# A change to a kernel

A Trainium2 kernel in raw Bass. Each change is traced through the code before it is run; then its result is given, and at the end why.

## The inputs

From the reference program:

~~~python
kernel_name = 'mk_decoder_preln_d1_seqx_r4_3c2e36'
~~~

The reference program's inputs, by name, type and shape:

~~~text
x: float32 [8, 256, 512]
ctx_2048: float32 [8, 256, 512]
mask_BxSx4224_bf0: bool [8, 256, 1056]
L0_attn_w_qkv: float32 [512, 1536]
L0_attn_w_out: float32 [512, 512]
L0_xattn_wq: float32 [512, 512]
L0_xattn_wk: float32 [512, 512]
L0_xattn_wv: float32 [512, 512]
L0_xattn_wo: float32 [512, 512]
L0_ffn_wg: float32 [512, 8]
L0_ffn_W: float32 [8, 512, 512]
L0_ffn_b: float32 [8, 512]
~~~

## The kernel

This version passes the check below. Parts that the changes do not touch are left out, as marked.

~~~python
import math
from contextlib import ExitStack
import concourse.bass as bass
from concourse import mybir
F32 = mybir.dt.float32
F32R = mybir.dt.float32r
BF16 = mybir.dt.bfloat16
F16 = mybir.dt.float16
I32 = mybir.dt.int32
U32 = mybir.dt.uint32
ALU = mybir.AluOpType
ACT = mybir.ActivationFunctionType
AX = mybir.AxisListType
P = 128
B, S, D = 8, 256, 512
DC = D // P
TB = S // P
NT = B * TB
H, HD = 16, 32
HG = P // HD
G = H // HG
E = 8
STAGED = 3
# ... lines 24 to 28 left out
    return bass.AP(tensor=ap.tensor, offset=ap.offset + offset, ap=[list(ap.ap[0])] + dims)
def wait(engine, semaphore, value):
    if not isinstance(value, int) or value > 0:
        engine.wait_ge(semaphore, value)
# ... lines 33 to 35 left out
def three_pass(pe_matmul, out, lhs, rhs, first=True, last=True, before_low=None):
# ... lines 37 to 49 left out
def self_attention(nc, ident, x, w_qkv, w_out, x1, xin, xr, xn, x1_out, x1_last_out, stage, stage_in, next_weights,
                   ctx, ctx_t, experts):
    scale = float(HD) ** -0.5
    LN_UNIT = 15.0 * math.log(2.0)
    NPROB, NPT = HG, 2 * HG
    with ExitStack() as cx:
        sb = lambda n, s, d=F32: cx.enter_context(nc.sbuf_tensor(n, s, d))
        ps = lambda n, s: cx.enter_context(nc.psum_tensor(n, s, F32))
        sem = lambda n: cx.enter_context(nc.semaphore(n))
# ... lines 59 to 84 left out
        consts, tick, tick_sp, tick_pool = sem("a_consts"), sem("a_tick"), sem("a_tick_sp"), sem("a_tick_pool")
# ... lines 86 to 89 left out
        job_done, job_hi, job_ev = sem("a_job_done"), sem("a_job_hi"), sem("a_job_ev")
# ... lines 91 to 99 left out
        SLOTS = {0: ["q2"], 1: ["k2"], 2: ["q3"], 3: ["k3"], 4: ["u0"], 5: ["u1"], 6: ["w0"], 7: ["w1"], 8: ["X0", "X1"],
                 10: ["y0"], 11: ["y1"], 12: ["q0"], 13: ["k0"], 14: ["q1"], 15: ["k1"]}
        NEXT, LATE = ("X0", "X1", "q0", "k0", "q1", "k1"), ("y0", "y1")
        ORDER = [j for s in sorted(SLOTS) for j in SLOTS[s]]
        PROLOGUE = [j for j in ORDER if j in NEXT]
        JOBS, HI_JOBS = len(ORDER), len(ORDER) - len(LATE)
        BANK = {j: i % 3 if i < JOBS - 1 else 1 for i, j in enumerate(ORDER)}
        HI_LAG, LO_LAG, DMA_LAG, RINV_LAG, WIDE_LAG, AV_LAG, R_LAG, ON_LAG, OT_HI_LAG, OT_LAG = 1, 2, 2, 2, 3, 7, 7, 8, 9, 10
        LO_JOB_LAG, PARTS_LAG = 1, {"u": 2, "w": 4}
        PASSES = ((0, 0), (1, 0), (0, 1), (1, 1), (2, 0))
# ... lines 110 to 152 left out
        def number(j, n):
            return [i for i in ORDER if has(i, n)].index(j)
# ... lines 155 to 160 left out
        def hi_at(j, n):
            if isinstance(n, int) and n < 0:
                return PROLOGUE.index(j)
            order = [i for i in ORDER if has(i, n) and i not in LATE]
# ... lines 165 to 167 left out
        def last_in_bank(j, n):
            first = isinstance(n, int) and n < 0
            here = PROLOGUE if first else [i for i in ORDER if has(i, n)]
            before = [i for i in here[:here.index(j)] if BANK[i] == BANK[j]]
# ... lines 172 to 179 left out
        def jobs_before(slot, lag, n):
            before = slot - lag
# ... lines 182 to 279 left out
        def _(pool):
# ... lines 281 to 291 left out
            def v_lower_parts(j, n):
                i, half, before = int(j[1]), v_half(j), v_at(j, n)
# ... lines 294 to 313 left out
            def slot(n, h):
# ... lines 315 to 327 left out
                if g is not None:
                    before = groups_before(h, WIDE_LAG, n)
# ... lines 330 to 363 left out
        CONSTS = 5
        @block.scalar
        def _(act):
# ... lines 367 to 377 left out
            def evac(j, n):
                last = n if j in NEXT else n - 1
# ... lines 380 to 393 left out
            def slot(n, h):
                e = head_at(h, 0, n)
                if e is not None:
                    g, j = divmod(e, HG)
                    act.wait_ge(shift_done, n * H + h + 1)
                    for q, cols in ((0, slice(0, P)), (1, slice(P, 3 * P))):
                        a = nc.scalar.activation(prob[:, e % NPROB, cols], prob[:, e % NPROB, cols], ACT.Exp, scale=-1.0,
                                                 bias=shift[:, e, q:q + 1], accum_out=rsum[:, g, q, j:j + 1])
# ... lines 402 to 424 left out
                if g is not None:
                    before = groups_before(h, R_LAG, n)
# ... lines 427 to 438 left out
        def _(pe):
            def job(j, n):
# ... lines 441 to 453 left out
                if last_in_bank(j, n):
                    pe.wait_ge(job_ev, job_at(*last_in_bank(j, n)) + 1)
# ... lines 456 to 458 left out
                elif crossed(j, n):
                    kind, i = crossed(j, n)[0], int(crossed(j, n)[1])
                    toks = slice(i * P, (i + 1) * P)
                    wait_next_split(pe, 3 * DC if kind == "v" else "qk".index(kind) * DC + i + 1)
# ... lines 463 to 487 left out
            def scores(g, n):
                pe.wait_ge(job_ev, job_at(f"k{g}", n - 1 if f"k{g}" in NEXT else n) + 1)
                wait(pe, mx_done, n * H + g * HG)
                pe.sem_inc(tick_pe, 1)
                products = ((0, 0), (0, 1), (1, 0))
# ... lines 493 to 501 left out
            def values(g, h, n):
                before, of = groups_before(h, AV_LAG, n), n if h >= AV_LAG else n - 1
                first_use = {0: "u1", G // 2: "w1"}.get(g)
                if first_use:
                    pe.wait_ge(v_mid_done, v_at(first_use, of) + 1)
                wait(pe, on_done, before)
                for j in range(HG):
                    pe.wait_ge(pt_in[j], before * 16 + 16)
                pe.sem_inc(tick_pe, 1)
                last = PASSES[-1]
                for a, z in PASSES:
                    if first_use and a == 2:
                        pe.wait_ge(v_done, v_at(first_use, of) + 1)
                    for k, seen, blocks in ((0, slice(0, S), slice(0, 2)), (1, slice(P, S), slice(2, 3))):
                        for j in range(HG):
                            at = (g * HG + j) * HD
                            m = nc.tensor.matmul(o_ps[j * HD:(j + 1) * HD, 0, seen], v_part[a][:, k, at:at + HD],
                                                 pt[:, (g * HG + j) % NPT, 3 * z + blocks.start:3 * z + blocks.stop, :]
                                                 .rearrange("p b s -> p (b s)"),
                                                 start=(a, z, k) == (0, 0, 0), stop=(a, z, k) == (*last, 1))
                m.then_inc(av_done, 1)
                pe.wait_ge(wide_done, before + 1)
                for q in range(TB):
                    m = nc.tensor.matmul(o_ps[:, 1, q * P:(q + 1) * P],
                                         rinv_wide[g % 2][:, q, :, :].rearrange("p j d -> p (j d)"), ident[:],
                                         start=True, stop=True)
                m.then_inc(r_done, 1)
            pe.wait_ge(consts, CONSTS)
# ... lines 530 to 550 left out
        def _(dve):
            def norm_stats(k, t):
                if t == 0:
# ... lines 554 to 557 left out
                    dve.sem_inc(tick, 1)
                nc.vector.bn_stats(stats[:, t, :], xin[:, t, :]).then_inc(ln_dve, 1)
            def norm_sums(k):
                for t in range(TB):
                    dve.wait_ge(ln_dve, k * 5 + 1 + t)
                    dve.sem_inc(tick, 1)
                    nc.vector.bn_aggr(mv[:, t, :], stats[:, t, :]).then_inc(ln_dve, 1)
                dve.wait_ge(ln_dve, k * 5 + 4)
                nc.vector.tensor_scalar(veps[:], mv[:, :, 1], EPS, None, ALU.add).then_inc(ln_dve, 1)
            def norm_apply(k, t):
                dve.wait_ge(ln_rstd, k + 1)
                nc.vector.tensor_scalar(xn[:, t, :], xin[:, t, :], mv[:, t, 0:1], rstd[:, t:t + 1],
                                        ALU.subtract, ALU.mult).then_inc(xn_ready, 1)
            def split_lo(piece):
                dve.wait_ge(w_split_hi, PIECES.index(piece) + 1)
                hi, lo, src = w_piece(piece)
                nc.vector.tensor_tensor(lo, src, hi.bitcast(F32), ALU.subtract).then_inc(w_split, 1)
            def evac(j, n):
                if j in LATE:
# ... lines 577 to 579 left out
                    nc.vector.tensor_tensor(rows, bank(j)[:, :], rows, ALU.add).then_inc(job_ev, 1)
                    return
                dve.wait_ge(job_hi, hi_at(j, n) + 1)
                if j[0] in "uw" and not crossed(j, n):
                    wait(dve, v_done, v_at(j, n) - 3)
                hi, lo, src = parts_of(j, n)
                hi = hi.bitcast(F32) if hi.dtype == F32R else hi
                nc.vector.tensor_tensor(lo, src, hi, ALU.subtract).then_inc(job_ev, 1)
# ... lines 588 to 592 left out
            dve.wait_ge(consts, CONSTS)
# ... lines 594 to 597 left out
            def slot(n, h):
                s = head_at(h, 0, n)
                if s is not None:
                    dve.wait_ge(s_done, n * H + (s // HG + 1) * HG)
                    wait(dve, p_done, n * H + h - NPROB + 1)
                    dve.sem_inc(tick, 1)
                    for q, cols in ((0, slice(0, P)), (1, slice(P, 3 * P))):
                        m = nc.vector.tensor_tensor_reduce(
                            out=prob[:, s % NPROB, cols], in0=s_ps[s % HG][:, q, 0:P * (q + 1)],
                            in1=mask[:, P * (1 - q):], scale=-scale, scalar=BIG, op0=ALU.add, op1=ALU.min,
                            accum_out=nmax[:, s, q:q + 1])
# ... lines 609 to 620 left out
                if g is not None:
                    dve.wait_ge(rs_done, groups_before(h, ON_LAG, n) + 1)
                    nc.vector.tensor_tensor(o_sb[g % 2][:], o_ps[:, 0, :], o_sb[g % 2][:], ALU.mult).then_inc(on_done, 1)
                g = group_at(h, RINV_LAG, n)
                if g is not None:
                    before = groups_before(h, RINV_LAG, n)
                    dve.wait_ge(ex_done, before * HG + HG)
# ... lines 628 to 650 left out
class Routing:
# ... lines 652 to 654 left out
    def __init__(self, nc, cx):
        sb = lambda n, s, d=F32: cx.enter_context(nc.sbuf_tensor("r_" + n, s, d))
        sem = lambda n: cx.enter_context(nc.semaphore("r_" + n))
        self.table = nc.dram_tensor("slots", [self.ROWS, 2], I32).ap()
        self.logits = sb("logits", [P, TB, E])
# ... lines 660 to 663 left out
        self.before, self.ones = sb("before", [P, P], BF16), sb("ones", [P, P], BF16)
# ... lines 665 to 669 left out
        self.consts, self.token_done, self.entries_in = sem("consts"), sem("token_done"), sem("entries_in")
# ... lines 671 to 673 left out
    CONSTS = 8
    def constants(self, nc, pool):
        nc.gpsimd.memset(self.before[:], 1.0).then_inc(self.consts, 1)
        nc.gpsimd.memset(self.ones[:], 1.0).then_inc(self.consts, 1)
        nc.gpsimd.iota(self.rank_i[:], pattern=[[-1, E]], base=E, channel_multiplier=0).then_inc(self.consts, 1)
        nc.gpsimd.iota(self.next_i[:], pattern=[[self.SLOTS_OF, E]], base=0, channel_multiplier=0).then_inc(self.consts, 1)
        nc.gpsimd.iota(self.entry[:, :, 0], pattern=[[P, TB]], base=0, channel_multiplier=1).then_inc(self.token_done, 1)
        pool.wait_ge(self.consts, 4)
        pool.wait_ge(self.token_done, 1)
        nc.gpsimd.tensor_copy(self.rank[:], self.rank_i[:]).then_inc(self.consts, 1)
        nc.gpsimd.tensor_copy(self.next[:], self.next_i[:]).then_inc(self.consts, 1)
        nc.gpsimd.tensor_copy(self.token[:], self.entry[:, :, 0]).then_inc(self.consts, 1)
        nc.gpsimd.affine_select(out=self.before[:], in_=self.before[:], compare_op=ALU.is_gt, fill=0.0, base=0,
                                pattern=[[1, P]], channel_multiplier=-1).then_inc(self.consts, 1)
    def choose(self, nc, dve, n):
        done = n * self.STEPS
        over_e = lambda t: free_ap(t, 0, [[1, TB], [0, E]])
        nc.vector.tensor_reduce(self.lmax[:], self.logits[:], AX.X, ALU.max).then_inc(self.step, 1)
        dve.wait_ge(self.step, done + 1)
        nc.vector.tensor_tensor(self.diff[:], self.logits[:], over_e(self.lmax[:]), ALU.subtract).then_inc(self.diff_done, 1)
        nc.vector.tensor_tensor(self.eq[:], self.logits[:], over_e(self.lmax[:]), ALU.is_equal).then_inc(self.step, 1)
# ... lines 695 to 701 left out
    def gates(self, nc, dve, n):
        dve.wait_ge(self.ex_done, n + 1)
        nc.vector.tensor_reduce(self.gsum[:], self.ex[:], AX.X, ALU.add).then_inc(self.gsum_done, 1)
# ... lines 705 to 720 left out
    def place_tokens(self, nc, dve, n):
        done = n * self.STEPS
        dve.wait_ge(self.ranks_done, n + 1)
        nc.vector.tensor_tensor(self.place[:], self.ranks_ps[:, 0:TB, :], free_ap(self.next[:], 0, [[0, TB], [1, E]]),
                                ALU.add).then_inc(self.step, 1)
        dve.wait_ge(self.step, done + 5)
        nc.vector.tensor_tensor(self.place[:], self.place[:], self.onehot[:], ALU.mult).then_inc(self.step, 1)
        nc.vector.tensor_tensor(self.next[:], self.next[:], self.ranks_ps[:, TB, :], ALU.add).then_inc(self.step, 1)
        dve.wait_ge(self.step, done + 7)
        nc.vector.tensor_reduce(self.slot[:], self.place[:], AX.X, ALU.add).then_inc(self.step, 1)
# ... lines 731 to 733 left out
    def store_entries(self, nc, pool, tick, n):
        pool.wait_ge(self.gate_done, n + 1)
        pool.wait_ge(self.slot_done, n + 1)
        pool.sem_inc(tick, 1)
# ... lines 738 to 740 left out
    def next_tokens(self, nc, pool, tick, n):
        pool.wait_ge(self.entries_in, (n + 1) * 16 * TB)
        pool.sem_inc(tick, 1)
        nc.gpsimd.tensor_scalar(self.token[:], self.token[:], float(S), None, ALU.add).then_inc(self.consts, 1)
        pool.wait_ge(self.consts, n + self.CONSTS + 1)
        pool.sem_inc(tick, 1)
        nc.gpsimd.tensor_copy(self.entry[:, :, 0], self.token[:]).then_inc(self.token_done, 1)
class Blocks:
    COUNT = NT + E - 1
    AHEAD, LOOK = 4, 3
    RX = 6
    KNOWN = -(-((B - 1) * S - E * (P - 1)) // P)
    REST = COUNT + LOOK - KNOWN
    CONSTS = 9
    def __init__(self, nc, cx, x2n, stage):
        sb = lambda n, s, d=F32: cx.enter_context(nc.sbuf_tensor("k_" + n, s, d))
        sem = lambda n: cx.enter_context(nc.semaphore("k_" + n))
        self.x2n, self.stage = x2n, stage
        columns = self.COUNT + self.LOOK
# ... lines 760 to 762 left out
        self.first_i, self.first = sb("first_i", [P, E], I32), sb("first", [P, E])
        self.number, self.over = sb("number", [P, E]), sb("over", [P, E, NT])
        self.blocks, self.cum, self.end = sb("blocks", [P, E]), sb("cum", [P, E, E]), sb("end", [P, E])
# ... lines 766 to 771 left out
        self.consts, self.step = sem("consts"), sem("step")
# ... lines 773 to 776 left out
    def constants(self, nc, pool):
        columns = self.COUNT + self.LOOK
        nc.gpsimd.memset(self.upto[:], 1.0).then_inc(self.consts, 1)
        nc.gpsimd.memset(self.reach[:], 0.0).then_inc(self.consts, 1)
        nc.gpsimd.iota(self.full_i[:], pattern=[[P, NT]], base=0, channel_multiplier=0).then_inc(self.consts, 1)
        nc.gpsimd.iota(self.block_i[:], pattern=[[1, columns]], base=0, channel_multiplier=0).then_inc(self.consts, 1)
        nc.gpsimd.iota(self.first_i[:], pattern=[[Routing.SLOTS_OF, E]], base=0, channel_multiplier=0)\
            .then_inc(self.consts, 1)
        pool.wait_ge(self.consts, 5)
        nc.gpsimd.affine_select(out=self.upto[:], in_=self.upto[:], compare_op=ALU.is_ge, fill=0.0, base=0,
                                pattern=[[1, E], [-1, E]], channel_multiplier=0).then_inc(self.consts, 1)
        nc.gpsimd.tensor_copy(self.full[:], self.full_i[:]).then_inc(self.consts, 1)
        nc.gpsimd.tensor_copy(self.block_no[:], self.block_i[:]).then_inc(self.consts, 1)
        nc.gpsimd.tensor_copy(self.first[:], self.first_i[:]).then_inc(self.consts, 1)
# ... lines 791 to 818 left out
    def known_blocks(self, nc, dve, routing):
        then = lambda instruction: self.then(dve, instruction)
        dve.wait_ge(self.consts, self.CONSTS)
# ... lines 822 to 845 left out
    def entries(self, sp, table, i, k):
# ... lines 847 to 852 left out
        sp.dma_start(place, table[bass.ds(row, P), :]).then_inc(self.tab_in[k % self.RX], 16)
    def rows(self, k, columns):
        place, part = divmod(k % self.RX, self.RX // STAGED)
# ... lines 856 to 858 left out
    def gather(self, pool, tick, k, batches):
        pool.sem_inc(tick, 1)
# ... lines 861 to 863 left out
    def first_gather(self, nc, pool, tick, experts, k):
# ... lines 865 to 869 left out
        self.gather(pool, tick, k, B - 1)
class ExpertWeights:
    BUFFER = (0, 1, 0, 1, 2, 3, 4, 2)
    def __init__(self, nc, cx, stage, xin, xn):
        sb = lambda n: cx.enter_context(nc.sbuf_tensor(n, [P, DC, E * D], F32R))
        sem = lambda n: cx.enter_context(nc.semaphore("e_" + n))
        self.hi, self.lo = sb("w_hi"), sb("w_lo")
        self.stage, self.rows = [[t[:]] for t in stage], [xin[:], xn[:]]
        self.hi_done, self.split = sem("hi_done"), sem("split")
        self.loaded = [sem(f"in{i}") for i in range(max(self.BUFFER) + 1)]
    def add_stages(self, bias_sb):
        self.stage += [[bias_sb[:, 0:DC * D].rearrange("p (c n) -> p c n", c=DC)], self.rows]
# ... lines 882 to 885 left out
    def parts(self, e):
        parts = self.stage[self.BUFFER[e]]
        size = DC // len(parts)
        return [(part, slice(i * size, (i + 1) * size)) for i, part in enumerate(parts)]
    def load(self, sp, w, e):
        if self.earlier(e):
            self.wait_split(sp, self.earlier(e)[-1])
        for part, chunks in self.parts(e):
            sp.dma_start(part, w[e][chunks.start * P:chunks.stop * P, :].rearrange("(c p) n -> p c n", p=P))\
                .then_inc(self.loaded[self.BUFFER[e]], 16)
    def high(self, nc, act, e):
        loads = sum(len(self.parts(i)) for i in self.earlier(e) + [e])
        act.wait_ge(self.loaded[self.BUFFER[e]], 16 * loads)
        for part, chunks in self.parts(e):
            m = nc.scalar.copy(self.place(e)[0][:, chunks, :], part)
        m.then_inc(self.hi_done, 1)
    def low(self, engine, e, pieces=range(DC)):
# ... lines 903 to 906 left out
        for c in pieces:
            part, chunks = next(p for p in self.parts(e) if c in range(p[1].start, p[1].stop))
            engine.tensor_tensor(lo[:, c, :], part[:, c - chunks.start, :], hi[:, c, :].bitcast(F32), ALU.subtract)\
                .then_inc(self.split, 1)
    def wait_split(self, engine, e):
# ... lines 912 to 918 stand in the diff
    KEYS = 2 * S
    KC = KEYS // P
    with ExitStack() as cx:
        sb = lambda n, s, d=F32: cx.enter_context(nc.sbuf_tensor("b_" + n, s, d))
        sem = lambda n: cx.enter_context(nc.semaphore("b_" + n))
        wo_raw = bias_sb[:, 0:DC * D].rearrange("p (c n) -> p c n", c=DC)
        views = cross_views(experts)
        wt_hi, wt_lo = ({n: views[n][part] for n in CROSS_PLACES} for part in range(2))
# ... lines 927 to 932 stand in the diff
        assert TB * D + DC * S == DC * D
        stats, mv = sb("stats", [P, 2, TB, 6]), sb("mv", [P, 2, TB, 2])
        veps, rstd = sb("veps", [P, 2, TB]), sb("rstd", [P, 2, TB])
        expo = sb("expo", [P, TB])
        smax, nmax, rsum, rinv = sb("smax", [P, TB]), sb("nmax", [P, TB]), sb("rsum", [P, TB]), sb("rinv", [P, TB])
        prob = sb("prob", [P, TB, KEYS])
        flat = prob[:].rearrange("p q k -> p (q k)")
        assert KC == DC and KEYS == D and 2 * S == D
        xt3 = flat.rearrange("p (c n) -> p c n", c=DC)
        unused = flat[:, 0:Routing.ROWS // P * 2].bitcast(I32).rearrange("p (k c) -> p k c", c=2)
        assert Routing.ROWS % P == 0
        ring = [cx.enter_context(nc.psum_tensor(f"b_bank{i}", [P, D], F32)) for i in range(RING)]
        wo_in = sem("wo_in")
        wg_in, x_in, xr_in, c_in, ct_in = (sem(n) for n in ("wg_in", "x_in", "xr_in", "c_in", "ct_in"))
        x2_out, xn3_out = x2n_out
        consts, unused_done, init_in = sem("consts"), sem("unused_done"), sem("init_in")
        tick, tick_pool = sem("tick"), sem("tick_pool")
        ln_dve, ln_rstd, xn_ready = sem("ln_dve"), sem("ln_rstd"), sem("xn_ready")
        ln3_dve, ln3_rstd, xn3_ready = sem("ln3_dve"), sem("ln3_rstd"), sem("xn3_ready")
        job_done, job_hi, job_ev = sem("job_done"), sem("job_hi"), sem("job_ev")
        c_hi, c_split = sem("c_hi"), sem("c_split")
# ... lines 954 to 961 stand in the diff
        def order(n):
            return ORDER if not isinstance(n, int) or n < B - 1 else LAST
        def count(j, n, kind):
            return n * len(kind(ORDER)) + kind(order(n)).index(j)
        done_at = lambda j, n: count(j, n, list) + 1
        ev_at = lambda j, n: count(j, n, ev_jobs) + 1
        hi_at = lambda j, n: count(j, n, hi_jobs) + 1
        def has_routing(n):
# ... lines 970 to 977 stand in the diff
            chunked = b[:, :].rearrange("p (c n) -> p c n", c=DC)
            if order(n) is LAST and j[0] == "p":
                return pt_hi[:, :, toks], pt_lo[:, :, toks], chunked
            if order(n) is LAST and j[0] == "o":
                return last_ot_hi[:, i, :], last_ot_lo[:, i, :], b[:, 0:S]
# ... lines 983 to 989 left out
        last_ot_hi, last_ot_lo = ((t[:].rearrange("p k n -> p (k n)")).rearrange("p (c n) -> p c n", c=DC)
                                  for t in (products.xt_hi, products.xt_lo))
        products.take(ring, (xr[:, 0, :], xr[:, 1, :], prob[:, 0, :]))
        block = cx.enter_context(nc.Block())
        @block.sync
        def _(sp):
            chunks = lambda t: t.rearrange("(c p) n -> p c n", p=P)
            channels = lambda b: ctx_t[b * D:(b + 1) * D, :] if isinstance(b, int) else ctx_t[bass.ds(b * D, D), :]
            half = E * D // 2
            def load_bias(i):
                sp.dma_start(bias_sb[:, i * half:(i + 1) * half],
                             bass.AP(tensor=bias.tensor, offset=bias.offset + i * half, ap=[[0, P], [1, half]]))\
                    .then_inc(bias_in, 16)
# ... lines 1003 to 1006 left out
            sp.dma_start(wo_raw, chunks(wo)).then_inc(wo_in, 16)
            sp.dma_start(cin, batch_rows(ctx, 1)).then_inc(c_in, 16)
            sp.wait_ge(x1_out, 16 * (B - 1))
            sp.dma_start(xin[:], batch_rows(x1, 2)).then_inc(x_in, 16)
            sp.wait_ge(x1_last_out, 16)
            sp.dma_start(xr[:], batch_rows(x1, 0)).then_inc(xr_in, 16)
            sp.dma_start(wg_sb[:], chunks(wg)).then_inc(wg_in, 16)
# ... lines 1014 to 1021 stand in the diff
                        sp.wait_ge(xn_ready, n * TB)
                        sp.dma_start(xin[:], batch_rows(x1, n + 2)).then_inc(x_in, 16)
                    sp.wait_ge(ct_split, n + 1)
                    load_ctx_t(n + 2)
                    sp.wait_ge(c_split, n + 1)
                    sp.dma_start(cin, batch_rows(ctx, n + 2)).then_inc(c_in, 16)
                sp.wait_ge(job_ev, ev_at("y1", n))
                sp.dma_start(batch_rows(x2n[:, 0:D], n), x2_sb[:]).then_inc(x2_out, 16)
                if more:
                    sp.dma_start(xr[:], batch_rows(x1, n + 1)).then_inc(xr_in, 16)
                sp.wait_ge(xn3_ready, (n + 1) * TB)
                sp.dma_start(batch_rows(x2n[:, D:], n), xn3_sb[:]).then_inc(xn3_out, 16)
            batch(0, True, True)
            with sp.Fori(1, B - 2) as n:
                batch(n, True, True)
            sp.wait_ge(ct_split, B - 1)
            sp.wait_ge(c_split, B - 1)
            for e in (4, 2):
                experts.load(sp, w, e)
# ... lines 1041 to 1048 stand in the diff
                blocks.entries(sp, routing.table, 0, k)
            experts.wait_split(sp, 5)
            load_bias(0)
            batch(B - 1, False, False)
            products.sync(sp)
        @block.gpsimd
        def _(pool):
            nc.gpsimd.memset(expo[:], -0.5).then_inc(consts, 1)
            pool.wait_ge(consts, 1)
# ... lines 1058 to 1060 left out
            def rstd_ln3(k):
                pool.wait_ge(ln3_dve, k * 5 + 5)
                nc.gpsimd.tensor_tensor(rstd[:, 1, :], veps[:, 1, :], expo[:], ALU.pow).then_inc(ln3_rstd, 1)
            nc.gpsimd.memset(unused, 0).then_inc(unused_done, 1)
            pool.wait_ge(unused_done, 1)
            nc.gpsimd.iota(unused[:, :, 0], pattern=[[1, Routing.ROWS // P]], base=B * S,
                           channel_multiplier=Routing.ROWS // P).then_inc(unused_done, 1)
# ... lines 1068 to 1072 left out
            blocks.constants(nc, pool)
# ... lines 1074 to 1087 left out
            routing.store_entries(nc, pool, tick_pool, B - 2)
            routing.next_tokens(nc, pool, tick_pool, B - 2)
            for stored in x2n_out:
                pool.wait_ge(stored, 16 * (B - 1))
            def rstd_tile(t):
# ... lines 1093 to 1102 stand in the diff
        def _(act):
            def hi_part(j, n):
                act.wait_ge(job_done, done_at(j, n))
                hi, _, src = parts_of(j, n)
                nc.scalar.copy(hi, src).then_inc(job_hi, 1)
# ... lines 1108 to 1113 left out
            def batch(n):
                for j in order(n):
                    if j[0] == "s":
                        q = int(j[1])
                        act.wait_ge(mx_done, n * TB + q + 1)
                        nc.scalar.activation(prob[:, q, :], bank(j, n)[:, :], ACT.Exp, scale=scale,
                                             bias=nmax[:, q:q + 1], accum_out=rsum[:, q:q + 1]).then_inc(ex_done, 1)
                    if j == "s1" and order(n) is ORDER:
                        ctx_t_hi(n + 1)
                    if j in hi_jobs(order(n)):
                        hi_part(j, n)
                    for e in FREE.get((j, n), ()) if isinstance(n, int) else ():
                        experts.high(nc, act, e)
                    if j == route_after(n) and order(n) is ORDER and has_routing(n):
                        routing.exponentials(nc, act, n - 1)
                    if j == "o3" and order(n) is ORDER:
# ... lines 1130 to 1135 left out
            routing.exponentials(nc, act, B - 2)
            batch(B - 1)
            act.wait_ge(job_done, done_at("y1", B - 1))
            experts.high(nc, act, 7)
            products.act(act)
# ... lines 1141 to 1155 stand in the diff
                    pe.wait_ge(job_ev, ev_at(last, of))
            def job(j, n):
                wait_bank(j, n)
                b, i = bank(j, n), int(j[-1])
                toks = slice(i * P, (i + 1) * P)
                rows = slice(i * P, (i + 1) * P)
                chunks = range(DC)
                if j[0] in "XY":
                    if j == "X0":
                        wait(pe, xn_ready, n * TB)
                    if j[0] == "Y":
                        pe.wait_ge(xn3_ready, n * TB + i + 1)
                    src = {"X": xn, "Y": xn3_sb}[j[0]]
                    for c in chunks:
                        m = nc.tensor.transpose(b[:, c * P:(c + 1) * P], src[:, i, c * P:(c + 1) * P], ident[:])
                elif j[0] in "qk":
                    if j == "q0":
                        pe.wait_ge(job_ev, ev_at("X1", n))
# ... lines 1174 to 1176 left out
                elif j[0] == "v":
# ... lines 1178 to 1180 left out
                elif j[0] == "s":
                    if i == 0 and not (isinstance(n, int) and n == 0):
                        pe.wait_ge(job_ev, ev_at("k3", n - 1))
# ... lines 1184 to 1187 left out
                elif j[0] == "p":
                    pe.wait_ge(ex_done, n * TB + i + 1 if order(n) is LAST else (n + 1) * TB)
                    for c in chunks if order(n) is LAST else ():
                        m = nc.tensor.transpose(b[:, c * P:(c + 1) * P], prob[:, i, c * P:(c + 1) * P], ident[:])
                    for k in range(2) if order(n) is ORDER else ():
                        for q in range(TB):
                            m = nc.tensor.transpose(b[:, (k * TB + q) * P:(k * TB + q + 1) * P],
                                                    prob[:, q, (2 * i + k) * P:(2 * i + k + 1) * P], ident[:])
                elif j[0] == "o":
                    if i == 0:
                        pe.wait_ge(job_ev, ev_at("p1", n))
                        wait(pe, c_split, n)
# ... lines 1200 to 1203 left out
                elif j[0] == "y":
                    if i == 0:
                        pe.wait_ge(job_ev, ev_at("o3", n))
                    if i == 0 and isinstance(n, int) and n == 0:
                        pe.wait_ge(wo_split, 2)
                    hi, lo = (last_ot_hi, last_ot_lo) if order(n) is LAST else (ot_hi, ot_lo)
                    m = three_pass(nc.tensor.matmul, b[:, :],
# ... lines 1211 to 1223 stand in the diff
            def batch(n):
                for j in order(n):
                    job(j, n)
# ... lines 1227 to 1232 stand in the diff
            products.pe(pe)
        @block.vector
        def _(dve):
            def norm_stats(which, k, src, done):
                for t in range(TB):
                    nc.vector.bn_stats(stats[:, which, t, :], src[:, t, :]).then_inc(done, 1)
                for t in range(TB):
                    dve.wait_ge(done, k * 5 + 1 + t)
                    dve.sem_inc(tick, 1)
                    nc.vector.bn_aggr(mv[:, which, t, :], stats[:, which, t, :]).then_inc(done, 1)
                dve.wait_ge(done, k * 5 + 4)
                nc.vector.tensor_scalar(veps[:, which, :], mv[:, which, :, 1], EPS, None, ALU.add).then_inc(done, 1)
            def norm_apply(which, dst, src, ready):
                for t in range(TB):
                    nc.vector.tensor_scalar(dst[:, t, :], src[:, t, :], mv[:, which, t, 0:1], rstd[:, which, t:t + 1],
                                            ALU.subtract, ALU.mult).then_inc(ready, 1)
            def ln2_stats(k):
                dve.wait_ge(x_in, (k - 1) * 16)
                dve.sem_inc(tick, 1)
                norm_stats(0, k - 2, xin, ln_dve)
            def ln2_apply(k):
                dve.wait_ge(ln_rstd, k - 1)
                norm_apply(0, xn, xin, xn_ready)
            def lo_part(j, n):
                dve.wait_ge(job_hi, hi_at(j, n))
                hi, lo, src = parts_of(j, n)
                nc.vector.tensor_tensor(lo, src, hi.bitcast(F32), ALU.subtract).then_inc(job_ev, 1)
# ... lines 1260 to 1267 left out
            def scores_max(j, n):
                q = int(j[1])
                dve.wait_ge(job_done, done_at(j, n))
                dve.sem_inc(tick, 1)
                nc.vector.tensor_reduce(smax[:, q:q + 1], bank(j, n)[:, :], AX.X, ALU.max).then_inc(max_done, 1)
                dve.wait_ge(max_done, n * TB + q + 1)
                nc.vector.tensor_scalar(nmax[:, q:q + 1], smax[:, q:q + 1], -scale, None, ALU.mult).then_inc(mx_done, 1)
            def add_output(j, n):
                i = int(j[1])
                if i == 0:
                    dve.wait_ge(xr_in, 16 * (n + 1))
                    wait(dve, x2_out, 16 * n)
                    dve.wait_ge(rinv_done, n + 1)
                dve.wait_ge(job_done, done_at(j, n))
                nc.vector.scalar_tensor_tensor(x2_sb[:, i, :], bank(j, n)[:, :], rinv[:, i:i + 1], xr[:, i, :],
                                               ALU.mult, ALU.add).then_inc(job_ev, 1)
            def move_rows(j, n):
                dve.wait_ge(job_done, done_at(j, n))
                nc.vector.tensor_copy(xt3[:, :, int(j[1]) * P:(int(j[1]) + 1) * P],
                                      bank(j, n)[:, :].rearrange("p (c n) -> p c n", c=DC)).then_inc(job_ev, 1)
# ... lines 1288 to 1302 stand in the diff
                        ctx_t_lo(n + 1)
                    if j == "o3":
                        ctx_lo(n + 1)
                    if j == "p1":
                        nc.vector.reciprocal(rinv[:], rsum[:]).then_inc(rinv_done, 1)
                    if j == "y1":
# ... lines 1309 to 1318 stand in the diff
                first = n * 5 + 3 * t
                dve.wait_ge(job_ev, ev_at(f"y{t}", n))
                dve.sem_inc(tick, 1)
                nc.vector.bn_stats(stats[:, 1, t, :], x2_sb[:, t, :]).then_inc(ln3_dve, 1)
                dve.wait_ge(ln3_dve, first + 1)
                dve.sem_inc(tick, 1)
                nc.vector.bn_aggr(mv[:, 1, t, :], stats[:, 1, t, :]).then_inc(ln3_dve, 1)
                dve.wait_ge(ln3_dve, first + 2)
                nc.vector.tensor_scalar(veps[:, 1, t:t + 1], mv[:, 1, t, 1:2], EPS, None, ALU.add).then_inc(ln3_dve, 1)
            def tile_apply(t, n):
                if t == 0:
                    wait(dve, xn3_out, 16 * n)
                dve.wait_ge(ln3_rstd, n + 1 + t)
# ... lines 1332 to 1338 stand in the diff
                scores_max("s1", n)
                lo_part("p0", n)
                lo_part("p1", n)
                routing.place_tokens(nc, dve, n - 1)
                routing.gates(nc, dve, n - 1)
                nc.vector.reciprocal(rinv[:], rsum[:]).then_inc(rinv_done, 1)
                lo_part("o0", n)
                experts.low(nc.vector, 3, (0, 1))
                lo_part("o1", n)
                experts.low(nc.vector, 3, (2, 3))
                lo_part("o2", n)
                experts.low(nc.vector, 4, (0, 1))
                lo_part("o3", n)
                blocks.known_blocks(nc, dve, routing)
                add_output("y0", n)
                tile_stats(0, n)
                experts.low(nc.vector, 4, (2, 3))
                add_output("y1", n)
# ... lines 1357 to 1360 left out
                move_rows("Y0", n)
                experts.low(nc.vector, 5, (1,))
                move_logits("l0", n)
                move_rows("Y1", n)
                experts.low(nc.vector, 5, (2, 3))
                move_logits("l1", n)
                dve.wait_ge(job_ev, ev_at("l1", n))
                dve.sem_inc(tick, 1)
# ... lines 1369 to 1373 left out
            dve.wait_ge(routing.consts, Routing.CONSTS)
# ... lines 1375 to 1378 left out
            products.dve(dve)
class Products:
    N = B * S
    BLOCKS, AHEAD, LOOK, RX, KNOWN = Blocks.COUNT, Blocks.AHEAD, Blocks.LOOK, Blocks.RX, Blocks.KNOWN
# ... lines 1383 to 1389 left out
    def __init__(self, nc, cx, ident, routing, blocks, experts, x2n_out, bias_sb, bias_in, out):
        sb = lambda n, s, d=F32: cx.enter_context(nc.sbuf_tensor("c_" + n, s, d))
        sem = lambda n: cx.enter_context(nc.semaphore("c_" + n))
        self.nc, self.ident, self.routing, self.blocks, self.experts = nc, ident, routing, blocks, experts
        self.x2n_out, self.bias_sb, self.bias_in, self.out = x2n_out, bias_sb, bias_in, out
# ... lines 1395 to 1411 left out
    def sync(self, sp):
        routing, blocks = self.routing, self.blocks
        BLOCKS, LOOK, RX, KNOWN = self.BLOCKS, self.LOOK, self.RX, self.KNOWN
        sp.wait_ge(routing.entries_in, 16 * NT)
        sp.wait_ge(blocks.at_done, 1)
# ... lines 1417 to 1422 left out
    def pool(self, pool):
        nc, routing, blocks, experts = self.nc, self.routing, self.blocks, self.experts
        BLOCKS, AHEAD, RX, KNOWN, BEHIND, YB, N = self.BLOCKS, self.AHEAD, self.RX, self.KNOWN, self.BEHIND, self.YB, self.N
# ... lines 1426 to 1442 left out
        def scatter(i, k):
# ... lines 1444 to 1446 left out
            pool.sem_inc(tick_pool, 1)
# ... lines 1448 to 1460 left out
    def act(self, act):
        nc, routing, blocks = self.nc, self.routing, self.blocks
        BLOCKS, AHEAD, LOOK, RX = self.BLOCKS, self.AHEAD, self.LOOK, self.RX
# ... lines 1464 to 1468 left out
        def gather_numbers(i, k):
            act.wait_ge(tab_in[k % RX], (turn(i, k) + 1) * 16)
            act.sem_inc(tick_act, 1)
# ... lines 1472 to 1484 left out
    def pe(self, pe):
        nc, ident, routing, blocks, experts = self.nc, self.ident, self.routing, self.blocks, self.experts
        BLOCKS, RX, KNOWN = self.BLOCKS, self.RX, self.KNOWN
# ... lines 1488 to 1500 left out
        def product(i, k):
            m = number_of(i, k)
            if k == KNOWN:
                pe.wait_ge(blocks.owner_done, 1)
# ... lines 1505 to 1507 left out
            pe.wait_ge(experts.split, e * DC + DC)
            if k >= 2:
                pe.wait_ge(bias_done, m - 1)
            y = three_pass(nc.tensor.matmul, y_ps[k % 2][:, :],
                           ([xt_hi[:, k % 2, c * P:(c + 1) * P] for c in range(DC)],
                            [xt_lo[:, k % 2, c * P:(c + 1) * P] for c in range(DC)]),
                           ([wt_hi[:, c, bass.ds(e * D, D)] for c in range(DC)],
                            [wt_lo[:, c, bass.ds(e * D, D)] for c in range(DC)]))
# ... lines 1516 to 1524 left out
    def dve(self, dve):
        nc, routing, blocks, experts = self.nc, self.routing, self.blocks, self.experts
        BLOCKS, RX, KNOWN, YB = self.BLOCKS, self.RX, self.KNOWN, self.YB
        number_of, turn, rows, owner_i = blocks.number_of, blocks.turn, blocks.rows, blocks.owner_i
        column, tab, bias_sb, bias_in, out_done = self.column, blocks.tab, self.bias_sb, self.bias_in, self.out_done
# ... lines 1530 to 1533 left out
        def finish(i, k):
            m = number_of(i, k)
            if k == KNOWN:
                dve.wait_ge(blocks.owner_done, 1)
            e = dve.value_load(owner_i[0:1, bass.ds(m, 1)] if not isinstance(m, int) else owner_i[0:1, m:m + 1],
# ... lines 1539 to 1544 left out
            nc.vector.tensor_tensor(y_sb[k % YB], y_ps[k % 2][:, :], bias_sb[:, bass.ds(e * D, D)], ALU.add)\
# ... lines 1546 to 1548 left out
            nc.vector.scalar_tensor_tensor(y_sb[k % YB], y_sb[k % YB], gate, rows(k, slice(0, D)),
                                           ALU.mult, ALU.add).then_inc(fin_done, 1)
        def step(i, k):
# ... lines 1552 to 1555 left out
            if isinstance(i, int) and k in LOWS:
                experts.low(nc.vector, *LOWS[k])
            if isinstance(i, int) and k == 1:
                blocks.other_blocks(nc, dve, routing)
            if k >= 1:
# ... lines 1561 to 1567 stand in the diff
        x2n = nc.dram_tensor("x2n", [B * S, 2 * D], F32).ap()
        stage_tensor = lambda i: cx.enter_context(nc.sbuf_tensor(f"stage{i}", [P, DC, D], F32))
        stage = [stage_tensor(i) for i in range(STAGED)]
        sem = lambda n: cx.enter_context(nc.semaphore(n))
        x1_out, x1_last_out, x2n_out = sem("x1_out"), sem("x1_last_out"), (sem("x2_out"), sem("xn3_out"))
        rows_tensor = lambda n: cx.enter_context(nc.sbuf_tensor(n, [P, TB, D], F32))
        xin, xr, xn = rows_tensor("xin"), rows_tensor("xr"), rows_tensor("xn")
        stage_in = [sem(f"stage_in{i}") for i in range(STAGED)]
        experts = ExpertWeights(nc, cx, stage, xin, xn)
        self_attention(nc, ident, x, w_qkv, w_out, x1, xin, xr, xn, x1_out, x1_last_out, stage, stage_in, (wq, wk, wv),
                       ctx, ctx_t, experts)
        routing = Routing(nc, cx)
        blocks = Blocks(nc, cx, x2n, stage)
        bias_sb, bias_in = cx.enter_context(nc.sbuf_tensor("bias_sb", [P, E * D], F32)), sem("bias_in")
# ... lines 1582 to 1588 stand in the diff
    import concourse.bacc as bacc
    import numpy as np
    from concourse.bass_utils import run_bass_kernel_spmd
    rows = lambda t: np.ascontiguousarray(np.asarray(t).reshape(B * S, D))
# ... lines 1593 to 1599 stand in the diff
    args = [nc.dram_tensor(n, a.shape, mybir.dt.from_np(a.dtype), kind="ExternalInput").ap()
            for n, a in arrays.items()]
    out = nc.dram_tensor("result", [B * S, D], F32, kind="ExternalOutput").ap()
    program(nc, *args, out)
    r = run_bass_kernel_spmd(nc, [arrays], core_ids=[0])
    return r.results[0]["result"].reshape(B, S, D)
~~~

## The check

Each version is built for the chip and then run in the instruction-level simulator with its race detector on. The run must end, and the outputs must be finite and agree with the reference within bounds. A version can fail by a data race, a semaphore race, a deadlock, NaN or inf, wrong values, a read of memory that it has not written, or a refusal by the build. The simulator fills memory that was never written with NaN and refuses most reads of bytes that still belong to an earlier tile. The race detector takes semaphore waits and drains, with what follows from them, as order. Queue order serves between TensorE's matmuls and transposes, except in the row-tile case below; on another engine it does not order a compute instruction's write after an earlier compute instruction's read, whatever the distance. It also counts as data races, when nothing orders them, two engines on one PSUM bank and 32-partition quadrant, reads included; two matmuls from different row tiles of one tiling mode into one bank and quadrant; and two Pool instructions in which different Q7 cores both read or both write the same 16 partitions, the cores being counted from each operand's start partition. A wait on an engine's compute instruction covers its earlier compute instructions. Most reads of SBUF or PSUM bytes last written under another tensor's name are refused, padding included.

## Change 1, to the kernel above

~~~diff
--- before.py
+++ after.py
@@ -912,7 +912,7 @@
         engine.wait_ge(self.split, e * DC + DC)
     def last_in(self, b):
         return max(e for e in range(E) if self.BUFFER[e] == b)
-def cross_attention(nc, ident, routing, blocks, products, x1, x1_out, x1_last_out, ctx, ctx_t, wo, wg,
+def cross_attention(nc, ident, routing, blocks, products, x1, x1_out, x1_last_out, ctx, ctx_t, wo, wg, wg_t,
                     x2n, x2n_out, xin, xr, xn, x2_sb, xn3_sb, bias, bias_sb, bias_in, stage, w, experts):
     scale = float(D) ** -0.5
     RING = 7
@@ -927,6 +927,9 @@
         (kt_hi, kt_lo), (xt_hi, xt_lo), (qt_hi, qt_lo) = views["kt"], views["xt"], views["qt"]
         (v_hi, v_lo), (pt_hi, pt_lo), (ot_hi, ot_lo) = views["values"], views["pt"], views["ot"]
         wg_sb = sb("wg", [P, DC, E])
+        wg_all = bias_sb[:].rearrange("p (e n) -> p e n", e=E)
+        unwanted = sb("unwanted", [P, 2, D], BF16)
+        wg_all_in, dots_done = sem("wg_all_in"), sem("dots_done")
         flat = stage[CONTEXTS][:].rearrange("p c n -> p (c n)")
         cin = flat[:, 0:TB * D].rearrange("p (t n) -> p t n", t=TB)
         cin_t = flat[:, TB * D:].rearrange("p (c n) -> p c n", c=DC)
@@ -954,8 +957,18 @@
         ct_hi, ct_split = sem("ct_hi"), sem("ct_split")
         wo_split = sem("wo_split")
         max_done, mx_done, ex_done, rinv_done = sem("max_done"), sem("mx_done"), sem("ex_done"), sem("rinv_done")
-        ORDER = ("X0 X1 s0 s1 q0 q1 p0 p1 q2 q3 o0 o1 o2 o3 k0 y0 y1 k1 k2 k3 v0 Y0 Y1 v1 l0 l1").split()
+        ORDER = ("X0 X1 s0 s1 q0 q1 p0 p1 q2 q3 o0 o1 o2 o3 k0 y0 y1 k1 k2 k3 v0 v1").split()
         FRONT = "Xqkv"
+        DOTS = {"k1": 1, "k2": 1, "k3": 1, "v0": 2, "v1": 1, "+X1": 2, "+s0": 2, "+s1": 2, "+q0": 1, "+q1": 1, "+p1": 1,
+                "+q2": 1}
+        LAST_DOTS = {"k1": 2, "k2": 2, "k3": 2, "v0": 5, "v1": 5}
+        assert sum(DOTS.values()) == sum(LAST_DOTS.values()) == TB * E
+        def dots_behind(j, n):
+            whole = LAST_DOTS if isinstance(n, int) and n == B - 2 else DOTS
+            def part(dots, key):
+                first = sum(c for i, c in enumerate(dots.values()) if i < list(dots).index(key)) if key in dots else 0
+                return range(first, first + dots.get(key, 0))
+            return part(whole, j), part(DOTS, "+" + j) if has_routing(n) else ()
         LAST = "s0 s1 p0 p1 o0 o1 o2 o3 y0 y1 Y0 l0 Y1 l1".split()
         ev_jobs = lambda js: [j for j in js if j[0] != "s"]
         hi_jobs = lambda js: [j for j in js if j[0] not in "syYl"]
@@ -970,8 +983,11 @@
             return not isinstance(n, int) or n > 0
         def route_after(n):
             return "q3"
+        def number(j, n):
+            i = order(n).index(j)
+            return i % RING if order(n) is LAST or i < 2 * RING else RING - 4 + (i - 2 * RING) % 4
         def bank(j, n):
-            return ring[order(n).index(j) % RING]
+            return ring[number(j, n)]
         def parts_of(j, n):
             b, i = bank(j, n), int(j[-1])
             toks = slice(i * P, (i + 1) * P)
@@ -1014,8 +1030,8 @@
             for e in (0, 1):
                 experts.load(sp, w, e)
             sp.wait_ge(wo_split, 2)
-            experts.load(sp, w, 5)
-            load_bias(1)
+            sp.dma_start(bias_sb[:], bass.AP(tensor=wg_t.tensor, offset=wg_t.offset, ap=[[0, P], [1, E * D]]))\
+                .then_inc(wg_all_in, 16)
             def batch(n, more, load):
                 if load:
                     if not (isinstance(n, int) and n == 0):
@@ -1041,8 +1057,11 @@
             sp.wait_ge(job_ev, ev_at("X1", B - 2))
             experts.load(sp, w, 6)
             batch(B - 2, True, False)
-            for e in (3, 7):
-                experts.load(sp, w, e)
+            experts.load(sp, w, 3)
+            sp.wait_ge(dots_done, (B - 1) * TB * E)
+            experts.load(sp, w, 5)
+            load_bias(1)
+            experts.load(sp, w, 7)
             sp.wait_ge(blocks.known_done, 2)
             sp.wait_ge(routing.entries_in, 16 * TB * (B - 1))
             for k in range(Blocks.KNOWN):
@@ -1093,10 +1112,10 @@
                 pool.wait_ge(ln3_dve, (B - 1) * 5 + 3 * (t + 1))
                 nc.gpsimd.tensor_tensor(rstd[:, 1, t:t + 1], veps[:, 1, t:t + 1], expo[:, t:t + 1], ALU.pow)\
                     .then_inc(ln3_rstd, 1)
+            rstd_tile(0)
             blocks.first_gather(nc, pool, tick_pool, experts, 0)
-            rstd_tile(0)
+            rstd_tile(1)
             blocks.first_gather(nc, pool, tick_pool, experts, 1)
-            rstd_tile(1)
             products.pool(pool)
         FREE = {("q3", B - 2): (0,), ("k3", B - 2): (1,), ("v1", B - 2): (2,), ("p1", B - 1): (3, 4), ("o3", B - 1): (5, 6)}
         @block.scalar
@@ -1141,15 +1160,14 @@
         @block.tensor
         def _(pe):
             def wait_bank(j, n):
-                before = order(n).index(j) - RING
-                if before >= 0:
-                    last, of = order(n)[before], n
+                same = [i for i in order(n)[:order(n).index(j)] if number(i, n) == number(j, n)]
+                if same:
+                    last, of = same[-1], n
                 elif isinstance(n, int) and n < 1:
                     return
                 else:
                     of = n - 1
-                    there = len(order(of))
-                    last = order(of)[max(i for i in range(there) if i % RING == before + RING)]
+                    last = [i for i in order(of) if number(i, of) == number(j, n)][-1]
                 if last[0] == "s":
                     pe.wait_ge(ex_done, of * TB + int(last[1]) + 1)
                 else:
@@ -1211,13 +1229,9 @@
                                    ([hi[:, c, toks] for c in chunks], [lo[:, c, toks] for c in chunks]),
                                    ([wt_hi["o"][:, c, :] for c in chunks], [wt_lo["o"][:, c, :] for c in chunks]))
                 else:
-                    if order(n) is LAST:
-                        pe.wait_ge(job_ev, ev_at(f"Y{i}", n))
-                    elif i == 0:
-                        pe.wait_ge(job_ev, ev_at("Y1", n))
-                    if i == 0 and isinstance(n, int) and n == 0:
+                    pe.wait_ge(job_ev, ev_at(f"Y{i}", n))
+                    if i == 0:
                         pe.wait_ge(wg_in, 16)
-                        pe.wait_ge(routing.consts, Routing.CONSTS)
                     for c in chunks:
                         m = nc.tensor.matmul(b[:, 0:E], xt3[:, c, toks], wg_sb[:, c, :], start=c == 0, stop=c == DC - 1)
                 m.then_inc(job_done, 1)
@@ -1227,6 +1241,7 @@
                     if j == ("o3" if order(n) is ORDER else "s1") and has_routing(n):
                         routing.count(nc, pe, n - 1)
             batch(0)
+            pe.wait_ge(routing.consts, Routing.CONSTS)
             with pe.Fori(1, B - 1) as n:
                 batch(n)
             batch(B - 1)
@@ -1288,15 +1303,37 @@
             def move_logits(j, n):
                 dve.wait_ge(job_done, done_at(j, n))
                 nc.vector.tensor_copy(routing.logits[:, int(j[1]), :], bank(j, n)[:, 0:E]).then_inc(job_ev, 1)
+            def dot(i, n):
+                e, t = divmod(i, TB)
+                if i == 0 and isinstance(n, int) and n == 0:
+                    dve.wait_ge(wg_all_in, 16)
+                if i == 0:
+                    dve.wait_ge(xn3_ready, (n + 1) * TB)
+                    dve.sem_inc(tick, 1)
+                if i >= 2 or has_routing(n):
+                    dve.wait_ge(dots_done, n * TB * E + i - 1)
+                    dve.sem_inc(tick, 1)
+                nc.vector.tensor_tensor_reduce(out=unwanted[:, i % 2, :], in0=xn3_sb[:, t, :], in1=wg_all[:, e, :], scale=1.0,
+                                               scalar=0.0, op0=ALU.mult, op1=ALU.add,
+                                               accum_out=routing.logits[:, t, e:e + 1]).then_inc(dots_done, 1)
             def batch(n):
                 of = {"s": scores_max, "y": add_output, "Y": move_rows, "l": move_logits}
                 for j in order(n):
                     of.get(j[0], lo_part)(j, n)
                     if j == route_after(n) and has_routing(n):
-                        dve.wait_ge(job_ev, ev_at("l1", n - 1))
+                        dve.wait_ge(dots_done, n * TB * E)
                         dve.sem_inc(tick, 1)
                         routing.choose(nc, dve, n - 1)
                         routing.gates(nc, dve, n - 1)
+                    if j == "k1":
+                        wait(dve, xn3_out, 16 * n)
+                        dve.wait_ge(ln3_rstd, n + 1)
+                        norm_apply(1, xn3_sb, x2_sb, xn3_ready)
+                    own, before = dots_behind(j, n)
+                    for i in own:
+                        dot(i, n)
+                    for i in before:
+                        dot(i, n - 1)
                     if j == "k0" and has_routing(n):
                         routing.place_tokens(nc, dve, n - 1)
                     if j == "s1":
@@ -1309,10 +1346,6 @@
                         dve.wait_ge(job_ev, ev_at("y1", n))
                         dve.sem_inc(tick, 1)
                         norm_stats(1, n, x2_sb, ln3_dve)
-                    if j == "k1":
-                        wait(dve, xn3_out, 16 * n)
-                        dve.wait_ge(ln3_rstd, n + 1)
-                        norm_apply(1, xn3_sb, x2_sb, xn3_ready)
                     if j in ("p1", "o1") and (not isinstance(n, int) or n < B - 2):
                         (ln2_stats if j == "p1" else ln2_apply)(n + 2)
             def tile_stats(t, n):
@@ -1332,7 +1365,7 @@
                 nc.vector.tensor_scalar(xn3_sb[:, t, :], x2_sb[:, t, :], mv[:, 1, t, 0:1], rstd[:, 1, t:t + 1],
                                         ALU.subtract, ALU.mult).then_inc(xn3_ready, 1)
             def last_batch(n):
-                dve.wait_ge(job_ev, ev_at("l1", n - 1))
+                dve.wait_ge(dots_done, n * TB * E)
                 dve.sem_inc(tick, 1)
                 routing.choose(nc, dve, n - 1)
                 scores_max("s0", n)
@@ -1561,7 +1594,7 @@
                 finish(i, k - 1)
         self.blocks_loop(dve, step)
         finish(0, BLOCKS - 1)
-def program(nc, x, ctx, ctx_t, w_qkv, w_out, wq, wk, wv, wo, wg, w, bias, out):
+def program(nc, x, ctx, ctx_t, w_qkv, w_out, wq, wk, wv, wo, wg, wg_t, w, bias, out):
     with ExitStack() as cx:
         ident = cx.enter_context(nc.sbuf_tensor("ident", [P, P], F32))
         x1 = nc.dram_tensor("x1", [B * S, D], F32).ap()
@@ -1582,7 +1615,7 @@
         experts.add_stages(bias_sb)
         x2_sb, xn3_sb = rows_tensor("x2_sb"), rows_tensor("xn3_sb")
         products = Products(nc, cx, ident, routing, blocks, experts, x2n_out, bias_sb, bias_in, out)
-        cross_attention(nc, ident, routing, blocks, products, x1, x1_out, x1_last_out, ctx, ctx_t, wo, wg,
+        cross_attention(nc, ident, routing, blocks, products, x1, x1_out, x1_last_out, ctx, ctx_t, wo, wg, wg_t,
                         x2n, x2n_out, xin, xr, xn, x2_sb, xn3_sb, bias, bias_sb, bias_in, stage, w, experts)
 def kernel(x, ctx_2048, mask_BxSx4224_bf0, L0_attn_w_qkv, L0_attn_w_out, L0_xattn_wq, L0_xattn_wk, L0_xattn_wv,
            L0_xattn_wo, L0_ffn_wg, L0_ffn_W, L0_ffn_b):
@@ -1593,7 +1626,8 @@
     columns = lambda t: np.swapaxes(np.asarray(t), -1, -2)
     arrays = {"x": rows(x), "ctx": rows(ctx_2048), "ctx_t": columns(ctx_2048).reshape(B * D, S), "w_qkv": L0_attn_w_qkv,
               "w_out": L0_attn_w_out, "wq": columns(L0_xattn_wq), "wk": columns(L0_xattn_wk),
-              "wv": columns(L0_xattn_wv), "wo": columns(L0_xattn_wo), "wg": L0_ffn_wg, "w": columns(L0_ffn_W),
+              "wv": columns(L0_xattn_wv), "wo": columns(L0_xattn_wo), "wg": L0_ffn_wg, "wg_t": columns(L0_ffn_wg),
+              "w": columns(L0_ffn_W),
               "bias": L0_ffn_b}
     arrays = {f"in_{n}": np.ascontiguousarray(a) for n, a in arrays.items()}
     nc = bacc.Bacc("TRN2", target_bir_lowering=False, num_devices=1)
~~~

### Trace

1. Hunks in order.
- `wg_t` enters the signature.
- `wg_all` (view of `bias_sb`), `unwanted` [P,2,D] BF16 and semaphores `wg_all_in`, `dots_done` are added.
- `ORDER` loses `Y0 Y1 l0 l1`; `DOTS`, `LAST_DOTS` and `dots_behind` appear.
- `number` replaces the bank index.
- On sync, expert 5 and `load_bias(1)` move after batch B-2, and the `wg_t` DMA takes their place.
- On Pool, each `rstd_tile` precedes its gather.
- On PE, `wait_bank` is rewritten, the `l` branch serves `LAST` only, and the consts wait moves after `batch(0)`.
- On DVE, `dot` is added, `choose` is gated by `dots_done`, and `norm_apply` is moved ahead of the dots.
- `last_batch` waits `dots_done`; host arrays gain `wg_t`.

2. Banks. `ORDER` has 22 jobs. Indices 0..13 take banks 0..6 twice: X0 0, X1 1, s0 2, s1 3, q0 4, q1 5, p0 6, p1 0, q2 1, q3 2, o0 3, o1 4, o2 5, o3 6. From 14, `RING - 4 + (i - 14) % 4` gives k0 3, y0 4, y1 5, k1 6, k2 3, k3 4, v0 5, v1 6. `wait_bank` picks the last same-numbered job: k0 waits o0, y0 waits o1, k2 waits k0, v1 waits k1. The next X0 waits p1 of n-1, and s1 waits k2 of n-1. For n=7, `LAST` s0 is on bank 0 and `of`=6 uses `ORDER`, so it waits p1 of 6; s1 waits q2 of 6. Every bank 0..6 has a user in `ORDER`, so the `[-1]` is never empty. Each waited job is evacuated on DVE, or for an `s` job on act, earlier in the same order, so no cycle forms. The act reader is covered because `lo_part` waits `job_hi`.

3. Dot schedule. In `DOTS`, k1 has {0}, k2 {1}, k3 {2}, v0 {3,4}, v1 {5}, +X1 {6,7}, +s0 {8,9}, +s1 {10,11}, +q0 12, +q1 13, +p1 14, +q2 15, which is 16. `LAST_DOTS` is 2+2+2+5+5 = 16. Does the conditional in the return swallow the tuple? No: it binds only to the second element. Batch 0 runs 0..5; batch 1 runs 6..15 of batch 0, then 0..5 of its own. Batch 6 runs 6..15 of 5, then all 16 of its own, provided the DVE passes it an integer 6. The calling lines are left out, but `n < B - 2` in `batch` has a purpose only for an integer B-2.

4. `dots_done` values. `dve.wait_ge(dots_done, n * TB * E + i - 1)` means that dot i-2 is complete, the previous writer of `unwanted[:, i % 2, :]`. For n=0, i=0 and 1 skip it and use fresh slots; i=2 waits 1. For n=1, i=0 waits 15, covering dot 14 of batch 0. A middle trip, n=3 with i=6, waits 53 = 48+5. `choose` in batch n waits 16n after dot 15 at q2, so all logits are in. `last_batch` waits 112, equal to 7 batches of 16. All increments come from DVE, so no two sources can meet a wait.

5. Does a dot overwrite `logits` still being read by `choose`? `choose` for n-1 runs at q3 of batch n, and the first dot of n comes at k1 behind `dve.wait_ge(xn3_ready, (n + 1) * TB)`. That counts `norm_apply`, a later DVE instruction, and a wait on it covers the earlier reads. The same wait orders the write of `xn3_sb` before its reads.

6. Does `norm_apply` at k1 of n+1 overwrite `xn3_sb` while dot 15 of n reads it? Queue order would not order this on DVE. The q3 wait on `16(n+1)` in batch n+1 precedes it and closes it. For `tile_apply` in batch 7 the 112 wait does so. The sync store is held by `wait(dve, xn3_out, 16 * n)`.

7. `bias_sb`. The `wo_raw` bytes are read by the splits; `sp.wait_ge(wo_split, 2)` precedes the `wg_t` DMA, as it did the expert 5 load. The DMA writes all 4096 columns with a partition-step-0 DRAM source, and the first dot waits `wg_all_in` 16. PE needs `wo_split` for y0 of batch 0, ahead of k1, so this cannot block. Expert 5 (lower half) and `load_bias(1)` (upper half) follow `sp.wait_ge(dots_done, 112)`, which is after every dot. `load_bias(0)` still follows `wait_split(5)`, and the order of the two bias loads is unchanged.

8. Can the later load deadlock? Act first needs expert 5 at o3 of batch 7. Sync reaches it after `xn3_ready` 14, split of expert 1, and 112 dots, all due by v1 of batch 6 or from expert 1's high part at k3. Expert 7 waits for the split of 4, done on DVE before y1 and needing nothing that follows on sync. Who runs the low parts of 0, 1 and 2 is left out.

9. Pool. `rstd_tile(0)` needs `ln3_dve` 35+3, produced by `tile_stats(0)` after y0; the gather then needs entries, issued after load 7, hence after `low(4,(2,3))`, which follows `tile_stats(0)` without waiting for a gather. `rstd_tile(1)` needs 35+6, after y1. No printed DVE line before it needs a gather. The body of `first_gather` is left out.

10. Removed waits. With no `Y` or `l` in `ORDER`, `xt3` aliases `prob` only in batch 7. Act writes `prob` for s0 of n+1 after `mx_done`, behind PE job s0, which follows the p reads; TensorE matmuls complete in program order per the Trainium skill's TensorE page. In the last batch, `Y` and `l` keep their `job_ev` waits, and `wg_in` is waited at i=0. Routing consts are waited before the Fori, where the first `count` occurs. `consts` cannot pass 8 beforehand without that routing work.

11. `tensor_tensor_reduce` reads two fp32 SBUF tensors that both start at partition 0; quadrants agree. `out` is BF16 scratch, never read; the sum goes to fp32 `logits`. Is this low-precision accumulation? The accumulated operand is fp32, so the check should not bite, though the builder's rule is unseen. Multiply, scale 1.0, add from 0.0 gives xn3·wg[:,e]; `wg_t` is [E,D], matching `"p (e n)"`. i = 2e+t fills all [t,e]. Only rounding differs from the matmul, so a routing tie flip is remote.

12. Space grows by 2 KiB. The large printed tensors (128 + 24 + 16 + 20 + 4 KiB) make 192, but small ones are left out, so the total cannot be formed. Two more semaphores are likewise uncounted. Host argument order (`wg`, `wg_t`, `w`, `bias`) matches `program`.

13. Nothing certain was found. The riskiest new access is the overwrite of `wg_all` by expert 5 and the bias, closed by `sp.wait_ge(dots_done, (B - 1) * TB * E)`. What remains is a build refusal over space or the BF16 output, or a left-out line. The forecast is that the version passes.

Verdict before the run: it passes the check (chance of passing: 84 in 100).

### Result

The version passed the check.

## Why change 1 passed

A near version deadlocked:

~~~text
DeadlockException: Deadlock detected!
simulate(): machine quiescent with 17 timeline(s) still parked — deadlock:
  Core 0: DVE waits for an instruction of its own.
  The program has branches, so an instruction said to be still to come may never run.
  Core 0: DVE is stuck at I-7448 (EventSemaphore, just before kernel.py:691): b_dots_done (Sem211) is 15 and must be >= 16. DVE I-8707 (ISA, kernel.py:1316) adds 1 on each pass of its loop, and DVE is stuck in that loop at I-7448; 41 more instructions would add to it.
  Core 0: ACT is stuck at I-5382 (Activation, kernel.py:710): r_diff_done (Sem168) is 0 and 
~~~

From that version to this one:

~~~diff
--- before.py
+++ after.py
@@ -960,6 +960,6 @@
         ORDER = ("X0 X1 s0 s1 q0 q1 p0 p1 q2 q3 o0 o1 o2 o3 k0 y0 y1 k1 k2 k3 v0 v1").split()
         FRONT = "Xqkv"
-        DOTS = {"k1": 1, "k2": 1, "k3": 1, "v0": 2, "v1": 1, "+X1": 2, "+s0": 2, "+s1": 1, "+q0": 1, "+q1": 1, "+p1": 1,
-                "+q2": 1, "+q3": 1}
+        DOTS = {"k1": 1, "k2": 1, "k3": 1, "v0": 2, "v1": 1, "+X1": 2, "+s0": 2, "+s1": 2, "+q0": 1, "+q1": 1, "+p1": 1,
+                "+q2": 1}
         LAST_DOTS = {"k1": 2, "k2": 2, "k3": 2, "v0": 5, "v1": 5}
         assert sum(DOTS.values()) == sum(LAST_DOTS.values()) == TB * E
~~~

The tightest place is the DVE order at `q3`. The code rules here: inside `batch`, the handler for job `q3` first runs `dve.wait_ge(dots_done, n * TB * E)` and `routing.choose`, and only afterwards reaches `dots_behind(j, n)`. DVE is one in-order queue, so every dot of batch n-1 must be issued by `q2`.

`"+q2": 1}` ends the schedule there. The dots of a batch's own front are 1+1+1+2+1 = 6 (0 to 5). The `+` entries are 2+2+2+1+1+1+1 = 10 (6 to 15). So dot 15 is issued at `q2`, and the count can reach 16 before the wait of batch 1.

The near version also sums to 16, so its assert passes, but `"+s1": 1` and `"+q3": 1` push dot 15 to `q3`, behind the wait. Its message fits: `b_dots_done` is 15 and must be at least 16, DVE waits for an instruction of its own, and the increment sits later in the same loop. ACT, stuck on `r_diff_done` at 0, follows from `choose` never starting.

The trace in hindsight. Step 4 decided it: "`choose` in batch n waits 16n after dot 15 at q2", resting on the ranges counted in step 3. Both recount correctly. 

Step 3 guessed that DVE gets an integer 6 for batch B-2. Had it not, only 6 × 16 + 6 = 102 dots would precede the wait for 112, so the completed run settles this. Steps 8 and 9 left open the low parts of experts 0 to 2 and `first_gather`; step 11 the BF16 `out`; step 12 space and semaphores. The pass settles those for build and simulator only; behaviour on a chip was not run.

To carry over. When work is spread over the jobs of a software pipeline on one in-order engine, check that its last piece is issued before that engine's own wait for the full count; an assert on the total does not show this.
